# A change to a kernel

A Trainium2 kernel in raw Bass. Each change is traced through the code before it is run; then its result is given, and at the end why.

## The inputs

From the reference program:

~~~python
kernel_name = 'mk_adaln_d1_jaxref_r8_2f5bc7'
~~~

The reference program's inputs, by name, type and shape:

~~~text
L0_attn_x: float32 [16, 256, 128]
L0_attn_W_DQ: float32 [128, 32]
L0_attn_W_UQ: float32 [32, 128]
L0_attn_W_QR: float32 [32, 64]
L0_attn_W_DKV: float32 [128, 32]
L0_attn_W_UK: float32 [32, 128]
L0_attn_W_UV: float32 [32, 128]
L0_attn_W_KR: float32 [128, 4]
L0_attn_W_O: float32 [128, 128]
L0_ffn_norm_weight: float32 [128]
L0_ffn_router_weight: float32 [8, 128]
L0_ffn_gate_up_weight: float32 [8, 704, 128]
L0_ffn_down_weight: float32 [8, 128, 352]
L0_ffn_residual_alpha: float32 []
L0_c: float32 [16, 128]
L0_wmod: float32 [128, 768]
~~~

## The kernel

This version passes the check below. Parts that the changes do not touch are left out, as marked.

~~~python
import math
import numpy as np
import concourse.bass as bass
from concourse import mybir
from contextlib import ExitStack
B, S, D = 16, 256, 128
P = 128
T = S // P
H, DH, DR, DL = 16, 8, 4, 32
DQK = DH + DR
E, HID = 8, 352
HW = 3 * P
NT = B * T
NTOK = B * S
SG = 8
STATS_AFTER = {-1: 1, 0: 2, 1: 3}
LN_EPS, RMS_EPS = 1e-5, 1e-6
SCALE = 1.0 / math.sqrt(DQK)
E_HI = float(np.exp(np.float32(80.0) * np.float32(SCALE)))
E_LO = float(np.exp(np.float32(-80.0) * np.float32(SCALE)))
RG = 4
NQ = H // RG
ROWS = DH + 4 * DR
GROUP = 32
RR = H * DR + 3 * DR
STAGES = (-3, -2, -1, 0, 1, 2, 3)
VW = 32
HALF = 16
QBLK = NTOK // P + 1
QROWS = QBLK * P
DUMMY = E * QBLK
NBLK = (2 * NTOK) // P + E - 1
EARLY = 12
FIRST = 37
assert FIRST <= (EARLY * 2 * S - E * (P - 1)) // P
PAYW = D + 3
PADID = 1 << 20
C_ID, C_UT, C_ONE, C_MASK, C_TRIG = 0, 128, 256, 384, 512
C_IOTA = C_TRIG + 2 * S
C_BASE0 = C_IOTA + E
C_IDS = C_BASE0 + E
C_BLK = C_IDS + 4 * B
C_PAD = C_BLK + 1
CW = C_PAD + PAYW
W_DQ, W_DKV, W_UQR = 0, 128, 256
W_UKV = W_UQR + H * (DH + DR)
W_KR = W_UKV + 2 * H * DH
W_O = W_KR + 3 * DR
W_R = W_O + D
W_NW = W_R + E
W_AL = W_NW + 1
W_CT = W_AL + 1
WW = W_CT + B
F_Q, F_R = 0, 128
F_K = F_R + RR
F_V = F_K + 128
FW = F_V + 128
def adaln_kernel(nc, x, consts, wsmall, wmod, gup, down, out):
    fp32, bf16 = mybir.dt.float32, mybir.dt.bfloat16
    i32, u32 = mybir.dt.int32, mybir.dt.uint32
    ALU, ACT, AX = mybir.AluOpType, mybir.ActivationFunctionType, mybir.AxisListType
    queue = nc.dram_tensor("queue", [(DUMMY + 1) * P, PAYW], fp32).ap()
    ydram = nc.dram_tensor("ydram", [2 * NTOK, D], fp32).ap()
    qdram = nc.dram_tensor("qdram", [2, ROWS, RG, NQ, S], fp32).ap()
    kdram = nc.dram_tensor("kdram", [2, ROWS, RG, NQ, S], fp32).ap()
    modrow = nc.dram_tensor("modrow", [B, 4 * D], fp32).ap()
    ctx = ExitStack()
    with ctx:
        def sb(name, shape, dt=fp32):
            return ctx.enter_context(nc.sbuf_tensor(name, shape, dt))
        def sem(name):
            return ctx.enter_context(nc.semaphore(name))
# ... lines 73 to 95 left out
        alpha = sb("alpha", [P, 1])
        bc = sb("bc", [P, 2, 3 * D])
        xn = sb("xn", [P, T * D])
        hT = sb("hT", [P, 2, S])
        cont = sb("cont", [P, 2, 2, S])
        rope = sb("rope", [RR, 2, 2, S])
        stq = sb("stq", [P, 2, NQ, S])
        stk = sb("stk", [P, 2, NQ, S])
        va = sb("va", [P, 2, T, H * VW])
        pt = sb("pt", [P, NQ, RG, 2 * S])
        ot = sb("ot", [P, 2, S])
        rden = sb("rden", [P, T * H])
        at = sb("at", [P, T, H * DH])
        aTs = sb("aTs", [P, S])
        wog = sb("wog", [P, D])
# ... lines 111 to 137 left out
        SC = ctx.enter_context(nc.psum_tensor("SC", [P, RG, 512], fp32))
        OB, FA, FB, BK = (ctx.enter_context(nc.psum_tensor(n, [P, 512], fp32)) for n in ("OB", "FA", "FB", "BK"))
        ident = cst[:, C_ID:C_ID + P]
        names = """cst_in x_in0 x_in ws_in wm_in w_in bc_in0 bc_in1 modrow_out dummy_out
            z_va z_half bf_ready fold_done fold_ready st6_ready shift1_ready mv1_ready rstd1_ready
            sil_ready mod_done modt_ready
            mod_step mrow_ready sign_ready stat_step base_init
            xn_ready xT_done hT_ready cont_done rope_done v_done cont_ready rope_ready v_ready stq0 stq1 stk0 stk1
            sc_done exp_done clip_done pv_done o_ready ot_done rden_ready norm_done at_done ats_ready wog_ready
            wo_done x2_ready st2_ready mv2_ready ve2_ready rstd2_ready t1_ready h2_ready h2t_done h2ts_ready
            ss_ready ve3_ready rstd3_ready pl_ready root3_ready cols_ready own_ready lg_done lg_ready mx_ready mi_ready
            oh_ready tot_ready dif_ready ex_ready rank_done pos_ready bank_free pd_ready w_ready
            den_ready q_out k_out dest_ready c0_ready id_ready scat0 scat1""".split()
        s = {n: sem(n) for n in names}
        stq_in, stk_in = [s["stq0"], s["stq1"]], [s["stk0"], s["stk1"]]
        bc_in, scat = [s["bc_in0"], s["bc_in1"]], [s["scat0"], s["scat1"]]
        DMA = 16
        def need(eng, sm, value):
            if isinstance(value, int) and value <= 0:
                return
            eng.wait_ge(sm, value)
        def apart(eng):
            eng.wait_ge(s["cst_in"], DMA)
        def schedule(emit):
            for i in range(-3, B):
                emit(i, *[0 <= i - behind < B for behind in STAGES])
        def batches(i):
            return [i - behind for behind in STAGES]
        def par(b):
            return b % 2
        def half(b):
            return b // 2
        def xtile(b, t=0, n=T):
            return slice((b * T + t) * D, (b * T + t + n) * D)
        def col(b):
            return slice(b, b + 1)
        NE1 = E - 1
        XBUF = 12
        DEEP = 3
# ... lines 177 to 193 left out
        ysb = sb("ysb", [P, XBUF, D])
        gba = stq[:, :, :, :].rearrange("p a j n -> p (a j n)").rearrange("p (b d) -> p b d", d=D)
        NCH = 8
        TCH = NT // NCH
        ybuf = [pt[:, 2 * n:2 * n + 2, :, :].rearrange("p j i c -> p (j i c)") for n in range(2)]
        GUB, XP, YP = (SC[:, 0:2, :], SC[:, 2:4, :]), FA, OB
        names2 = """table_step table_ready pad_ready padded z_wgu wgu_ready gba_in xt_done xts_ready gu_done
            sg_ready hid_ready y_done y_ready yin0 yin1 yin2 yin3 yin4 yin5 yin6 yin7
            sum1 sum2 sum3 out_done""".split()
        s.update({n: sem(n) for n in names2})
        xb_in = [sem(f"xb_in{n}") for n in range(XBUF)]
        yscat = [sem(f"yscat{n}") for n in range(XBUF)]
        def slot(b):
            return b % XBUF
        def uses(b):
            return b // XBUF
        REGS = 4
        def listed(b, kind):
            j, part = (b, 0) if b < FIRST else (b - FIRST, 1)
            return bi[j:j + 1, part, kind:kind + 1]
        def expert_registers(eng):
            experts = [eng.alloc_register(f"expert{n}") for n in range(REGS)]
            def load(b):
                if b >= NBLK:
                    return
                if b in (0, FIRST):
                    need(eng, s["table_ready"], 1 + (b == FIRST))
                eng.reg_load([experts[b % REGS]], listed(b, 0))
            def expert(b):
                return nc.snap(experts[b % REGS]).with_bounds(min_val=0, max_val=E - 1)
            return load, expert
        block = ctx.enter_context(nc.Block())
        @block.sync
        def _(sp):
            xv = x.rearrange("b (t p) d -> p (b t) d", p=P)
            xs = xall[:, :].rearrange("p (n d) -> p n d", d=D)
            sp.dma_start(xs[:, 0:8, :], xv[:, 0:8, :]).then_inc(s["x_in0"], DMA)
            sp.dma_start(ws[:, :], wsmall).then_inc(s["ws_in"], DMA)
            sp.dma_start(wm[:, :], wmod).then_inc(s["wm_in"], DMA)
            sp.dma_start(cst[:, :], consts).then_inc(s["cst_in"], DMA)
            for n in range(1, 4):
                sp.dma_start(xs[:, 8 * n:8 * n + 8, :], xv[:, 8 * n:8 * n + 8, :]).then_inc(s["x_in"], DMA)
            sp.wait_ge(s["mrow_ready"], 1)
            sp.dma_start(modrow, mrow[:, :]).then_inc(s["modrow_out"], DMA)
            sp.wait_ge(s["cst_in"], DMA)
            sp.dma_start(queue[DUMMY * P:(DUMMY + 1) * P, :], cst[:, C_PAD:C_PAD + PAYW]).then_inc(s["dummy_out"], DMA)
            sp.wait_ge(s["modrow_out"], DMA)
            def load_bc(a):
                apart(sp)
                need(sp, s["h2_ready"], a - 1)
                src = modrow[col(a), 0:3 * D].to_broadcast([P, 3 * D])
                sp.dma_start(bc[:, par(a), :], src).then_inc(bc_in[par(a)], DMA)
            def section(dram, f, first, rows):
                return dram[par(f)][first:first + rows].rearrange("r i j n -> (r i j) n")
            def keys_out(f):
                need(sp, s["cont_ready"], f + 1)
                need(sp, stk_in[par(f)], half(f) * (DMA * RG))
                sp.dma_start(section(kdram, f, 0, DH), cont[:, par(f), 1, :]).then_inc(s["k_out"], DMA)
                need(sp, s["rope_ready"], f + 1)
                for c in range(2):
                    rows = kdram[par(f)][DH + 2 * DR * c:DH + 2 * DR * (c + 1)].rearrange("r i j n -> r (i j) n")
                    src = rope[H * DR + DR * c:H * DR + DR * c + 2 * DR, par(f), c:c + 1, :]
                    sp.dma_start(rows, src.to_broadcast([2 * DR, H, S])).then_inc(s["k_out"], DMA)
            def queries_out(f):
                need(sp, stq_in[par(f)], half(f) * (DMA * RG))
                sp.dma_start(section(qdram, f, 0, DH), cont[:, par(f), 0, :]).then_inc(s["q_out"], DMA)
                for n in range(2):
                    rows = section(qdram, f, DH + 2 * DR * n, 2 * DR).rearrange("(c p) n -> p c n", c=2)
                    sp.dma_start(rows, rope[0:H * DR, par(f), :, :]).then_inc(s["q_out"], DMA)
            def stack(dram, dst, arrived, written, f):
                need(sp, s[written], 3 * DMA * (f + 1))
                need(sp, s["sc_done"], NQ * f - NQ)
                for i in range(RG):
                    sp.dma_start(dst[GROUP * i:GROUP * i + ROWS, par(f), :, :], dram[par(f)][:, i])\
                      .then_inc(arrived[par(f)], DMA)
            def emit(i, pre, front, vproj, attn, back, norm, route):
                g, f, v, a, r, u, q = batches(i)
                if vproj:
                    stack(kdram, stk, stk_in, "k_out", v)
                    stack(qdram, stq, stq_in, "q_out", v)
                if front:
                    keys_out(f)
                if attn and a < B - 1:
                    load_bc(a)
                if front:
                    queries_out(f)
                if i == B - 2:
                    sp.dma_start(gu[:, :], gup).then_inc(s["w_in"], DMA)
                    sp.dma_start(dn[:, :], down).then_inc(s["w_in"], DMA)
            schedule(emit)
            def load(b):
                _, rows = nc.values_load_multi_w_load_instructions(
                    listed(b, 1), engines=[mybir.EngineType.SP], min_val=0, max_val=DUMMY * P)
                need(sp, yscat[slot(b)], uses(b) * DMA)
                sp.dma_start(xb[:, slot(b), :], queue[bass.ds(rows[0], P), :]).then_inc(xb_in[slot(b)], DMA)
            def pad(e):
                _, rows = nc.values_load_multi_w_load_instructions(
                    padi[0:1, e:e + 1], engines=[mybir.EngineType.SP], min_val=0, max_val=DUMMY * P - P)
                sp.dma_start(queue[bass.ds(rows[0], P), :], cst[:, C_PAD:C_PAD + PAYW]).then_inc(s["padded"], DMA)
            def queues_begun():
                sp.wait_ge(scat[0], EARLY // 2 * 4 * DMA)
                sp.wait_ge(scat[1], EARLY // 2 * 4 * DMA)
            def queues_written():
                sp.wait_ge(scat[0], B // 2 * 4 * DMA)
                sp.wait_ge(scat[1], B // 2 * 4 * DMA)
                sp.wait_ge(s["dummy_out"], DMA)
                sp.wait_ge(s["padded"], E * DMA)
            sp.wait_ge(s["table_ready"], 1)
            queues_begun()
            for b in range(3):
                load(b)
            load_bc(B - 1)
            for b in range(3, 22):
                load(b)
            sp.wait_ge(s["pad_ready"], 1)
            for e in range(E):
                load(22 + e)
                pad(e)
            for b in range(22 + E, FIRST):
                load(b)
            sp.wait_ge(s["sc_done"], NQ * B)
            gb_rows = modrow[:, 3 * D:4 * D].rearrange("(o b) d -> o b d", o=1)
            sp.dma_start(gba[:, :, :], gb_rows.to_broadcast([P, B, D])).then_inc(s["gba_in"], DMA)
            sp.wait_ge(s["table_ready"], 2)
            queues_written()
# ... lines 319 to 335 left out
        def _(pe):
# ... lines 337 to 342 left out
            pe.wait_ge(s["cst_in"], DMA)
            def fold():
                pe.wait_ge(s["ws_in"], DMA)
                mm(FA[:, 0:F_K - 3 * DR], ws[0:DL, W_DQ:W_DQ + P], ws[0:DL, W_UQR:W_UKV], start=True, stop=True)
                mm(FB[:, 0:2 * H * DH], ws[0:DL, W_DKV:W_DKV + P], ws[0:DL, W_UKV:W_KR], start=True, stop=True)\
                    .then_inc(s["fold_done"], 1)
            fold()
            def scores(a, j):
                if j == 0:
                    need(pe, stq_in[par(a)], (half(a) + 1) * (DMA * RG))
                    need(pe, stk_in[par(a)], (half(a) + 1) * (DMA * RG))
                need(pe, s["exp_done"], NQ * a + j)
                for kt in range(T):
                    for i in range(RG):
                        at_ = slice(GROUP * i, GROUP * i + ROWS)
                        last = mm(SC[:, i, kt * S:S + kt * P], stk[at_, par(a), j, kt * P:(kt + 1) * P],
                                  stq[at_, par(a), j, kt * P:S], start=True, stop=True)
                last.then_inc(s["sc_done"], 1)
            def modulation_left():
                pe.wait_ge(s["modt_ready"], 1)
                pe.wait_ge(s["mrow_ready"], 1)
                pe.wait_ge(s["bf_ready"], 2)
            def values(a, j):
                need(pe, s["clip_done"], NQ * a + (j + 1))
                if j == 0:
                    need(pe, s["v_ready"], a + 1)
# ... lines 369 to 372 left out
                for kt in range(T):
                    for i in range(RG):
                        n = hf * (H // 2) + g * RG + i
                        last = mm(OB[VW * i:VW * i + VW, g * S + kt * P:(g + 1) * S],
                                  va[:, par(a), kt, n * VW:(n + 1) * VW], pt[:, j, i, kt * S:S + kt * P],
                                  start=(kt == 0 and hf == 0), stop=(kt == 1 and hf == 1))
                last.then_inc(s["pv_done"], 1)
            def ranks(q):
                need(pe, s["tot_ready"], q + 1)
                R = FB[:, 0:3 * E]
                mm(R[:, 0:E], ut_bf[:, :], tot[:, 0:E], start=True, stop=True)
                mm(R[:, E:2 * E], ut_bf[:, :], tot[:, E:2 * E], start=True, stop=False)
                mm(R[:, E:2 * E], one_bf[:, :], tot[:, 0:E], start=False, stop=True)
                mm(R[:, 2 * E:3 * E], one_bf[:, :], tot[:, 0:E], start=True, stop=False)
                mm(R[:, 2 * E:3 * E], one_bf[:, :], tot[:, E:2 * E], start=False, stop=True)\
                    .then_inc(s["rank_done"], 1)
            def outputs_back(r):
                need(pe, s["o_ready"], r + 1)
                need(pe, s["x2_ready"], r)
                for t in range(T):
                    for n in range(2):
                        last = nc.tensor.transpose(BK[:, (2 * t + n) * P:(2 * t + n + 1) * P],
                                                   ot[:, n, t * P:(t + 1) * P], ident)
                last.then_inc(s["ot_done"], 1)
            def normed_across(u, bank):
                need(pe, s["h2_ready"], u + 1)
                need(pe, s["h2ts_ready"], u)
                for t in range(T):
                    last = nc.tensor.transpose(bank[:, t * P:(t + 1) * P], h2[:, t, :], ident)
                last.then_inc(s["h2t_done"], 1)
            def attended_across(r):
                need(pe, s["norm_done"], r + 1)
                for t in range(T):
                    last = nc.tensor.transpose(BK[:, t * P:(t + 1) * P], at[:, t, :], ident)
                last.then_inc(s["at_done"], 1)
            def logits(u):
                need(pe, s["h2ts_ready"], u + 1)
                for t in range(T):
                    last = mm(FB[:, t * E:(t + 1) * E], h2Ts[:, t * P:(t + 1) * P],
                              ws[:, W_R:W_R + E], start=True, stop=True)
                last.then_inc(s["lg_done"], 1)
            def project(r):
                need(pe, s["ats_ready"], r + 1)
                need(pe, s["wog_ready"], r + 1)
                for t in range(T):
                    last = mm(BK[:, S + t * D:S + (t + 1) * D], aTs[:, t * P:(t + 1) * P], wog[:, :],
                              start=True, stop=True)
                last.then_inc(s["wo_done"], 1)
            def across(b):
                need(pe, xb_in[slot(b)], (uses(b) + 1) * DMA)
                need(pe, s["xts_ready"], b)
                if b == 0:
                    need(pe, s["h2ts_ready"], B - 2)
                nc.tensor.transpose(XP[:, 0:P], xb[:, slot(b), 0:D], ident).then_inc(s["xt_done"], 1)
            def emit(i, pre, front, vproj, attn, back, norm, route):
                g, f, v, a, r, u, q = batches(i)
                if front:
                    if i == -2:
                        pe.wait_ge(s["fold_ready"], 1)
                    need(pe, s["xn_ready"], f + 1)
                    need(pe, s["cont_ready"], f)
                    need(pe, s["h2ts_ready"], q + 1)
                    for t in range(T):
# ... lines 436 to 474 left out
                if norm:
                    if front:
                        need(pe, s["cont_ready"], f + 1)
                    normed_across(u, FA)
                if attn:
                    values(a, 0)
                if back:
                    attended_across(r)
                if attn:
                    scores(a, 3)
                if norm:
                    if vproj:
                        need(pe, s["v_ready"], v + 1)
                    else:
                        need(pe, s["bank_free"], q + 1)
                    logits(u)
                if back:
                    project(r)
                if attn:
                    values(a, 1)
            schedule(emit)
            load_expert, expert = expert_registers(pe)
            def gate_up(b):
                need(pe, s["wgu_ready"], b + 1)
                need(pe, s["xts_ready"], b + 1)
                need(pe, s["hid_ready"], b - 1)
                if b == 0:
                    need(pe, s["exp_done"], NQ * B)
                for n in range(2):
                    for c in range(3):
                        last = mm(GUB[b % 2][:, n, c * P:(c + 1) * P], wgu[:, b % 2, n, c * P:(c + 1) * P],
                                  xTs[:, b % DEEP, :], start=True, stop=True)
                last.then_inc(s["gu_done"], 1)
            def down_(b):
                need(pe, s["hid_ready"], b + 1)
                need(pe, s["y_ready"], b)
                if b == 0:
                    need(pe, s["o_ready"], B)
                e = expert(b)
                for n in range(3):
                    last = mm(YP[:, 0:D], hidT[:, b % DEEP, n * P:(n + 1) * P],
                              dn[:, bass.ds(e * (3 * D) + n * D, D)], start=(n == 0), stop=(n == 2))
                last.then_inc(s["y_done"], 1)
# ... lines 518 to 549 left out
                if n + 3 < NBLK:
                    across(n + 3)
                if n >= 1:
                    down_(n - 1)
                last_batches(n)
                load_expert(n + 2)
        @block.scalar
        def _(act):
            af = nc.scalar.activation
            act.wait_ge(s["ws_in"], DMA)
            af(scT[:, :], ws[:, W_CT:W_CT + B], ACT.Silu).then_inc(s["sil_ready"], 1)
            def exps(a, j):
                need(act, s["sc_done"], NQ * a + (j + 1))
                need(act, s["pv_done"], NQ * a + (j - 3))
                af(pt[:, j, :, 0:S + P], SC[:, :, 0:S + P], ACT.Exp, scale=SCALE).then_inc(s["exp_done"], 1)
            def copy_out(r):
                need(act, s["pv_done"], NQ * r + NQ)
                need(act, s["ot_done"], r)
                af(ot[:, :, :].rearrange("p g n -> p (g n)"), OB[:, :], ACT.Copy).then_inc(s["o_ready"], 1)
            def normalise(g):
                groups = {0: 1, SG // T: 2, SG // T + 2: NT // SG}
                if g in groups:
                    act.wait_ge(s["shift1_ready"], groups[g])
                need(act, s["xT_done"], g)
                for t in range(T):
                    cols = slice(g * T + t, g * T + t + 1)
                    last = af(xn[:, t * D:(t + 1) * D], xall[:, xtile(g, t, 1)], ACT.Identity,
                              scale=rstd1[:, cols], bias=shift1[:, cols])
                last.then_inc(s["xn_ready"], 1)
            def odds(q):
                need(act, s["dif_ready"], q + 1)
                af(ex[:, par(q), :], dif[:, par(q), :], ACT.Exp).then_inc(s["ex_ready"], 1)
            def squares(u):
                need(act, s["h2_ready"], u + 1)
                need(act, s["ve3_ready"], u)
                for t in range(T):
                    need(act, s["ss_ready"], 2 * u + t)
                    af(sqj[:, :], h2[:, t, :], ACT.Square, scale=D ** -0.5, accum_out=ss[:, t:t + 1])\
                        .then_inc(s["ss_ready"], 1)
            def normed_in(u, bank):
                need(act, s["h2t_done"], u + 1)
                need(act, s["lg_done"], u)
                af(h2Ts[:, :], bank[:, 0:S], ACT.Copy).then_inc(s["h2ts_ready"], 1)
            def attended_in(r):
                need(act, s["at_done"], r + 1)
                need(act, s["wo_done"], r)
                af(aTs[:, :], BK[:, 0:S], ACT.Copy).then_inc(s["ats_ready"], 1)
            def queue_rows(u):
                need(act, s["rstd3_ready"], u + 1)
                need(act, scat[par(u)], half(u) * (DMA * 4))
                for t in range(T):
                    last = af(pl[:, par(u), t, :, 0:D], h2[:, t:t + 1, :].to_broadcast([P, 2, D]), ACT.Copy,
                              scale=rstd3[:, t:t + 1])
                last.then_inc(s["pl_ready"], 1)
            load_expert, expert = expert_registers(act)
            def scaled(b):
                need(act, s["gu_done"], b - 1)
                af(wgu[:, b % 2, :, 0:HID],
                   gu[:, bass.ds(expert(b) * (2 * HID), 2 * HID)].rearrange("p (n h) -> p n h", n=2), ACT.Copy,
                   scale=ws[:, W_NW:W_NW + 1]).then_inc(s["wgu_ready"], 1)
            def gates(b):
                need(act, s["gu_done"], b + 1)
                need(act, s["hid_ready"], b - 1)
                af(sg[:, b % 2, :], GUB[b % 2][:, 0, 0:HW], ACT.Silu).then_inc(s["sg_ready"], 1)
            def emit(i, pre, front, vproj, attn, back, norm, route):
                g, f, v, a, r, u, q = batches(i)
                if front:
                    if i == -2:
                        act.wait_ge(s["modt_ready"], 1)
                    need(act, s["xT_done"], f + 1)
                    need(act, s["v_done"], f - 1)
                    af(hT[:, par(f), :], FA[:, 0:S], ACT.Identity, scale=ca1T[:, col(f)], bias=saT[:, col(f)])\
                        .then_inc(s["hT_ready"], 1)
                if attn:
                    exps(a, 0)
                if pre:
                    normalise(g)
                if back:
                    copy_out(r)
                if attn:
                    exps(a, 1)
                if front:
                    need(act, s["cont_done"], f + 1)
                    need(act, s["q_out"], 3 * DMA * (f - 1))
                    need(act, s["k_out"], 3 * DMA * (f - 1))
                    af(cont[:, par(f), :, :].rearrange("p c n -> p (c n)"), FA[:, :], ACT.Copy)\
                        .then_inc(s["cont_ready"], 1)
                if route:
                    odds(q)
                if norm:
                    squares(u)
                if attn:
                    exps(a, 2)
                if vproj:
                    if i == -1:
                        act.wait_ge(s["z_va"], 2)
                    need(act, s["v_done"], v + 1)
                    need(act, s["pv_done"], NQ * v - NQ)
                    for hf in range(2):
                        cols = slice(hf * (H // 2) * VW, (hf + 1) * (H // 2) * VW)
                        dst = va[:, par(v), :, cols].rearrange("p t (h w) -> p t h w", w=VW)
                        last = af(dst[:, :, :, hf * HALF:hf * HALF + DH],
                                  FB[:, 0:S].rearrange("p (t f h v) -> p t f h v", t=T, f=2, v=DH)[:, :, hf], ACT.Copy)
                    last.then_inc(s["v_ready"], 1)
                if norm:
                    normed_in(u, FA)
                if a == B - 1:
                    act.wait_ge(s["w_in"], 2 * DMA)
                    act.wait_ge(s["z_wgu"], 1)
                    load_expert(0)
                    load_expert(1)
                    scaled(0)
                if back:
                    attended_in(r)
                if a == B - 1:
                    scaled(1)
                if attn:
                    exps(a, 3)
                if norm:
                    queue_rows(u)
# ... lines 670 to 695 left out
        def _(dve):
            V = nc.vector
# ... lines 698 to 723 left out
            dve.wait_ge(s["fold_done"], 1)
            cp(wf[:, F_Q:F_K - 3 * DR], FA[:, 0:F_K - 3 * DR])
            cp(wf[:, F_K - 3 * DR:F_K], ws[:, W_KR:W_KR + 3 * DR])
            cp(wf[:, F_K:FW], FB[:, 0:2 * H * DH])
            ts(ws[:, W_R:W_R + E], ws[:, W_R:W_R + E], ws[:, W_NW:W_NW + 1], None, ALU.mult)\
                .then_inc(s["fold_ready"], 1)
# ... lines 730 to 738 left out
            for src, dst in ((0, 0), (3, 3)):
# ... lines 740 to 747 left out
                stt(out=mrow[:, dst * D:(dst + 1) * D], in0=mabs[:, :], scalar=0.5, in1=msgn[:, :],
                    op0=ALU.max, op1=ALU.mult).then_inc(s["mod_step" if dst == 0 else "mrow_ready"], 1)
                step += 3
            def clip(a, j):
                need(dve, s["exp_done"], NQ * a + (j + 1))
                diag = pt[:, j, :, :].rearrange("p i (n c) -> p (i n) c", c=2 * P)[:, :, 0:P]
                mask = cst[:, C_MASK:C_MASK + P].rearrange("p (o c) -> p o c", o=1).to_broadcast([P, 2 * RG, P])
                stt(out=diag, in0=diag, scalar=E_LO, in1=mask, op0=ALU.max, op1=ALU.min)
                off = pt[:, j, :, P:2 * P]
                ts(off, off, E_LO, E_HI, ALU.max, ALU.min).then_inc(s["clip_done"], 1)
            def residual(u):
                need(dve, s["ve2_ready"], u)
                need(dve, s["wo_done"], u + 1)
                tt(xall[:, xtile(u)], BK[:, S:S + T * D], xall[:, xtile(u)], ALU.add).then_inc(s["x2_ready"], 1)
            def second_stats(u):
                need(dve, s["x2_ready"], u + 1)
                for t in range(T):
                    last = V.bn_stats(st2[:, t, :], xall[:, xtile(u, t, 1)])
                last.then_inc(s["st2_ready"], 1)
                need(dve, s["st2_ready"], u + 1)
                for t in range(T):
                    last = V.bn_aggr(mv2[:, t, :], st2[:, t, :])
                last.then_inc(s["mv2_ready"], 1)
            def centre(u):
                need(dve, s["mv2_ready"], u + 1)
                need(dve, bc_in[par(u)], (half(u) + 1) * DMA)
                for t in range(T):
                    last = stt(out=t1[:, t, :], in0=xall[:, xtile(u, t, 1)], scalar=mv2[:, t, 0:1],
                               in1=bc[:, par(u), D:2 * D], op0=ALU.subtract, op1=ALU.mult)
                last.then_inc(s["t1_ready"], 1)
            def modulate(u):
                need(dve, s["t1_ready"], u + 1)
                need(dve, s["rstd2_ready"], u + 1)
                need(dve, s["pl_ready"], u)
                for t in range(T):
                    last = stt(out=h2[:, t, :], in0=t1[:, t, :], scalar=rstd2[:, t:t + 1],
                               in1=bc[:, par(u), 2 * D:3 * D], op0=ALU.mult, op1=ALU.add)
                last.then_inc(s["h2_ready"], 1)
            def choose(u):
                need(dve, s["lg_done"], u + 1)
# ... lines 788 to 805 left out
            def places(q):
                need(dve, s["rank_done"], q + 1)
                rank = FB[:, 0:3 * E]
                tt(pos[:, :, :], rank[:, 0:T * E].rearrange("p (t e) -> p t e", e=E),
                   base[:, :].rearrange("p (o e) -> p o e", o=1).to_broadcast([P, T, E]), ALU.add)\
                    .then_inc(s["pos_ready"], 1)
            def counts(q):
                need(dve, s["pos_ready"], q + 1)
                tt(base[:, :], FB[:, 2 * E:3 * E], base[:, :], ALU.add).then_inc(s["bank_free"], 1)
            def margins(q):
                need(dve, s["ex_ready"], q - 1)
                need(dve, s["rstd3_ready"], q + 1)
                need(dve, s["mx_ready"], q + 1)
                for t in range(T):
                    last = stt(out=dif[:, par(q), t:t + 1], in0=mx[:, t, 1:2], scalar=mx[:, t, 0:1],
                               in1=rstd3[:, t:t + 1], op0=ALU.subtract, op1=ALU.mult)
                last.then_inc(s["dif_ready"], 1)
            def own_places(q):
                need(dve, s["oh_ready"], q + 1)
                tt(pd[:, :, :, :], oh[:, par(q), :, :, :],
                   pos[:, :, :].rearrange("p t (o e) -> p t o e", o=1).to_broadcast([P, T, 2, E]), ALU.mult)\
                    .then_inc(s["pd_ready"], 1)
            heads = BK[:, :].rearrange("p (m w) -> p m w", w=HALF)
            def sums(r):
                need(dve, s["ot_done"], r + 1)
                need(dve, s["at_done"], r)
                V.reciprocal(rden[:, :], heads[:, :, DH]).then_inc(s["rden_ready"], 1)
            def attended(r):
                need(dve, s["rden_ready"], r + 1)
                tt(at[:, :, :].rearrange("p t (m w) -> p (t m) w", w=DH), heads[:, :, 0:DH],
                   rden[:, :].rearrange("p (m o) -> p m o", o=1).to_broadcast([P, T * H, DH]), ALU.mult)\
                    .then_inc(s["norm_done"], 1)
            def shares(q):
                need(dve, s["ex_ready"], q + 1)
                ts(den[:, :], ex[:, par(q), :], 1.0, None, ALU.add).then_inc(s["den_ready"], 1)
            def weights(q):
                need(dve, s["cols_ready"], q)
                need(dve, s["den_ready"], q + 1)
                V.reciprocal(wts[:, :, 0], den[:, :]).then_inc(s["c0_ready"], 1)
                need(dve, s["pd_ready"], q + 1)
                need(dve, scat[par(q)], half(q) * (DMA * 4))
                with nc.allow_low_precision(reason="whole numbers of rows, written as integers"):
                    V.tensor_reduce(dest[:, par(q), :], pd[:, :, :, :].rearrange("p t k e -> p (t k) e"),
                                    AX.X, ALU.add).then_inc(s["dest_ready"], 1)
                need(dve, s["c0_ready"], q + 1)
                tt(wts[:, :, 1], ex[:, par(q), :], wts[:, :, 0], ALU.mult)\
                    .then_inc(s["w_ready"], 1)
            steps = [0]
            def chain(ins):
                steps[0] += 1
                ins.then_inc(s["table_step"], 1)
                dve.wait_ge(s["table_step"], steps[0])
            J = cst[:, C_BLK:C_BLK + 1]
            def block_ends():
                chain(V.tensor_tensor_scan(bend[:, :], cst[:, C_ONE:C_ONE + E], nbf[:, :], 0.0, ALU.mult, ALU.add))
                chain(ts(wrow[:, :], nbf[:, :], -1.0, float(QBLK), ALU.mult, ALU.add))
            def block_experts():
                chain(ts(ge[:, :], bend[:, :], J, None, ALU.is_le))
                chain(V.tensor_reduce(bf_[:, 0:1], ge[:, 0:NE1], AX.X, ALU.add))
            def block_rows():
                chain(tt(gw[:, :], ge[:, 0:NE1], wrow[:, 0:NE1], ALU.mult))
                chain(V.tensor_reduce(bf_[:, 1:2], gw[:, :], AX.X, ALU.add))
            def first_counts():
                dve.wait_ge(s["bank_free"], EARLY)
                chain(tt(cnti[:, :], base[:, :], cst[:, C_BASE0:C_BASE0 + E], ALU.subtract))
            def first_blocks():
                chain(ts(cnti[:, :], cnti[:, :], P.bit_length() - 1, None, ALU.arith_shift_right))
                chain(cp(nbf[:, :], cnti[:, :]))
            def first_table():
                cp(bi[:, 0, 0:1], bf_[:, 0:1])
                ts(bi[:, 0, 1:2], bf_[:, 1:2], J, float(P), ALU.add, ALU.mult).then_inc(s["table_ready"], 1)
            def first_done():
                chain(ts(ends[:, :], bend[:, :], float(FIRST), None, ALU.min))
                cp(done[:, 0:1], ends[:, 0:1])
                chain(tt(done[:, 1:E], ends[:, 1:E], ends[:, 0:NE1], ALU.subtract))
            def left_counts():
                chain(ts(cnti[:, :], cnt[:, :], float(P - 1), None, ALU.add))
                chain(ts(cnti[:, :], cnti[:, :], P.bit_length() - 1, None, ALU.arith_shift_right))
            def left_blocks():
                chain(cp(nbf[:, :], cnti[:, :]))
                chain(tt(nbf[:, :], nbf[:, :], done[:, :], ALU.subtract))
            def left_weights():
                chain(tt(ends[:, 0:NE1], done[:, 1:E], done[:, 0:NE1], ALU.subtract))
                chain(tt(wrow[:, 0:NE1], wrow[:, 0:NE1], ends[:, 0:NE1], ALU.add))
            def left_rows():
                chain(ts(bf_[:, 1:2], bf_[:, 1:2], done[:, 0:1], J, ALU.add, ALU.add))
                chain(ts(bf_[:, 2:3], bf_[:, 1:2], -1.0, float(DUMMY), ALU.mult, ALU.add))
            def left_table():
                chain(stt(out=bf_[:, 3:4], in0=bf_[:, 2:3], scalar=ge[:, NE1:E], in1=bf_[:, 1:2],
                          op0=ALU.mult, op1=ALU.add))
                cp(bi[:, 1, 0:1], bf_[:, 0:1])
                ts(bi[:, 1, 1:2], bf_[:, 3:4], float(P), None, ALU.mult).then_inc(s["table_ready"], 1)
            def taken(b):
                need(dve, s["xt_done"], b + 1)
                need(dve, s["gu_done"], b - DEEP + 1)
                cp(xTs[:, b % DEEP, :], XP[:, 0:P]).then_inc(s["xts_ready"], 1)
                need(dve, yscat[slot(b)], uses(b) * DMA)
                ts(ysb[:, slot(b), :], xb[:, slot(b), 0:D], xb[:, slot(b), D + 2:D + 3], None, ALU.mult)\
                    .then_inc(s["own_ready"], 1)
            def emit(i, pre, front, vproj, attn, back, norm, route):
                g, f, v, a, r, u, q = batches(i)
                if norm:
                    residual(u)
                if back:
                    clip(r, 3)
                if norm:
                    second_stats(u)
                if route:
                    places(q)
                if norm:
                    centre(u)
                if route:
                    counts(q)
                if attn:
                    clip(a, 0)
                if q == EARLY - 1:
                    first_counts()
                if norm:
                    modulate(u)
                if route:
                    margins(q)
                if front:
                    need(dve, s["rope_done"], f + 1)
                    need(dve, s["q_out"], 3 * DMA * (f - 1))
                    need(dve, s["k_out"], 3 * DMA * (f - 1))
                    tt(rope[:, par(f), :, :], FB[0:RR, 0:S].rearrange("p (o n) -> p o n", o=1).to_broadcast([RR, 2, S]),
                       cst[0:RR, C_TRIG:C_TRIG + 2 * S].rearrange("p (c n) -> p c n", c=2), ALU.mult)\
                        .then_inc(s["rope_ready"], 1)
                if q == EARLY - 1:
                    first_blocks()
                if route:
                    own_places(q)
                if back:
                    sums(r)
                if q == EARLY - 1:
                    block_ends()
                if route:
                    shares(q)
                if back:
                    attended(r)
                if q == EARLY - 1:
                    block_experts()
                if route:
                    weights(q)
                if attn:
                    clip(a, 1)
                if q == EARLY - 1:
                    block_rows()
                if attn:
                    clip(a, 2)
                if q == EARLY - 1:
                    first_table()
                if norm:
                    choose(u)
                if i in STATS_AFTER:
                    dve.wait_ge(s["x_in"], 3 * DMA)
                    stats(STATS_AFTER[i])
            schedule(emit)
            def hidden(b):
                need(dve, s["sg_ready"], b + 1)
                need(dve, s["y_done"], b - DEEP + 1)
                tt(hidT[:, b % DEEP, :], sg[:, b % 2, :], GUB[b % 2][:, 1, 0:HW], ALU.mult).then_inc(s["hid_ready"], 1)
            def weighted(b):
                need(dve, s["y_done"], b + 1)
                need(dve, s["own_ready"], b + 1)
                stt(out=ysb[:, slot(b), :], in0=YP[:, 0:D], scalar=xb[:, slot(b), D:D + 1],
                    in1=ysb[:, slot(b), :], op0=ALU.mult, op1=ALU.add).then_inc(s["y_ready"], 1)
# ... lines 973 to 1059 left out
        def _(pool):
            G = nc.gpsimd
# ... lines 1062 to 1066 left out
            def finish_stats(m):
                grp = slice(m * SG, (m + 1) * SG)
                pool.wait_ge(s["mv1_ready"], m + 1)
                G.tensor_tensor(rstd1[:, grp], var1[:, grp], mhalf[:, 0:SG], ALU.pow).then_inc(s["rstd1_ready"], 1)
                pool.wait_ge(s["rstd1_ready"], m + 1)
                G.tensor_tensor(shift1[:, grp], nmean1[:, grp], rstd1[:, grp], ALU.mult)\
                    .then_inc(s["shift1_ready"], 1)
# ... lines 1074 to 1083 left out
            def second_root(u):
                need(pool, s["mv2_ready"], u + 1)
                G.tensor_tensor(ve2[:, :], mv2[:, :, 1], epst[:, 0:T], ALU.add).then_inc(s["ve2_ready"], 1)
                need(pool, s["ve2_ready"], u + 1)
                need(pool, s["h2_ready"], u)
                G.tensor_tensor(rstd2[:, :], ve2[:, :], mhalf[:, 0:T], ALU.pow).then_inc(s["rstd2_ready"], 1)
            def gated_projection(r):
                need(pool, bc_in[par(r)], (half(r) + 1) * DMA)
                need(pool, s["wo_done"], r)
                G.tensor_tensor(wog[:, :], ws[:, W_O:W_O + D], bc[:, par(r), 0:D], ALU.mult)\
                    .then_inc(s["wog_ready"], 1)
            def result_rows(q):
                need(pool, s["pl_ready"], q + 1)
                ids = cst[:, C_IDS + 2 * T * q:C_IDS + 2 * T * (q + 1)]
                G.tensor_copy(pl[:, par(q), :, :, D + 1].bitcast(i32),
                              ids.bitcast(i32).rearrange("p (t k) -> p t k", k=2)).then_inc(s["id_ready"], 1)
            def third_root(u):
                need(pool, s["ss_ready"], 2 * u + 2)
# ... lines 1102 to 1112 left out
            def shares_of(q):
                need(pool, s["w_ready"], q + 1)
                need(pool, s["root3_ready"], q + 1)
                G.tensor_tensor(pl[:, par(q), :, :, D], wts[:, :, :],
                                alpha[:, :].rearrange("p (t k) -> p t k", t=1).to_broadcast([P, T, 2]), ALU.mult)
                own = root3[:, par(q), :].rearrange("p (t k) -> p t k", k=1).to_broadcast([P, T, 2])
                G.tensor_tensor(pl[:, par(q), :, :, D + 2], wts[:, :, :], own, ALU.mult)\
                    .then_inc(s["cols_ready"], 1)
            def send(q, n):
                if n == 0:
                    shares_of(q)
                    need(pool, s["dest_ready"], q + 1)
                    need(pool, s["id_ready"], q + 1)
                    need(pool, s["cols_ready"], q + 1)
                G.indirect_dma_start(queue, bass.IndirectOffsetOnAxis(dest[:, par(q), n:n + 1], 0),
                                     pl[:, par(q), n // 2, n % 2, :], None).then_inc(scat[par(q)], DMA)
            def emit(i, pre, front, vproj, attn, back, norm, route):
                g, f, v, a, r, u, q = batches(i)
                sent = 0 <= q - 1
                if norm:
                    second_root(u)
                if sent:
                    send(q - 1, 2)
                if back:
                    gated_projection(r)
                if sent:
                    send(q - 1, 3)
                if route:
                    result_rows(q)
                if norm:
                    third_root(u)
                if route:
                    send(q, 0)
                    send(q, 1)
                if i in STATS_AFTER:
                    finish_stats(STATS_AFTER[i])
# ... lines 1149 to 1151 left out
            def results_out(b):
                need(pool, s["y_ready"], b + 1)
                pool.reg_add(bound, below, 1)
                G.indirect_dma_start(ydram, bass.IndirectOffsetOnAxis(xb[:, slot(b), D + 1:D + 2].bitcast(u32), 0),
                                     ysb[:, slot(b), :], None, bounds_check=bound, oob_is_err=False)\
                 .then_inc(yscat[slot(b)], DMA)
            def odds(q):
                need(pool, s["dif_ready"], q + 1)
                G.tensor_tensor(ex[:, par(q), :], ebase[:, :], dif[:, par(q), :], ALU.pow).then_inc(s["ex_ready"], 1)
            def roots(n):
                if n == 2:
                    third_root(14)
                if n == 5:
                    second_root(15)
                if n == 9:
                    third_root(15)
# ... lines 1168 to 1219 left out
def host_layout(a):
    w = np.zeros((P, WW), np.float32)
    def grouped(m, rows):
        return m.reshape(DL, NQ, RG, rows).transpose(0, 3, 2, 1).reshape(DL, H * rows)
    w[0:DL, W_DQ:W_DQ + D] = a["L0_attn_W_DQ"].T
# ... lines 1225 to 1241 left out
def kernel(**inputs):
# ... lines 1243 to 1249 left out
    args = [nc.dram_tensor(n, v.shape, mybir.dt.float32, kind="ExternalInput").ap() for n, v in arrays.items()]
    out = nc.dram_tensor("out", (B, S, D), mybir.dt.float32, kind="ExternalOutput").ap()
# ... lines 1252 to 1255 left out
~~~

## The check

Each version is built for the chip and then run in the instruction-level simulator with its race detector on. The run must end, and the outputs must be finite and agree with the reference within bounds. A version can fail by a data race, a semaphore race, a deadlock, NaN or inf, wrong values, a read of memory that it has not written, or a refusal by the build. The simulator fills memory that was never written with NaN and refuses most reads of bytes that still belong to an earlier tile.

## Change 1, to the kernel above

~~~diff
--- before.py
+++ after.py
@@ -222,6 +222,29 @@
             def expert(b):
                 return nc.snap(experts[b % REGS]).with_bounds(min_val=0, max_val=E - 1)
             return load, expert
+        def section(dram, f, first, rows):
+            return dram[par(f)][first:first + rows].rearrange("r i j n -> (r i j) n")
+        def keys_out(eng, f):
+            need(eng, s["cont_ready"], f + 1)
+            need(eng, stk_in[par(f)], half(f) * (DMA * RG))
+            eng.dma_start(section(kdram, f, 0, DH), cont[:, par(f), 1, :]).then_inc(s["k_out"], DMA)
+            need(eng, s["rope_ready"], f + 1)
+            for c in range(2):
+                rows = kdram[par(f)][DH + 2 * DR * c:DH + 2 * DR * (c + 1)].rearrange("r i j n -> r (i j) n")
+                src = rope[H * DR + DR * c:H * DR + DR * c + 2 * DR, par(f), c:c + 1, :]
+                eng.dma_start(rows, src.to_broadcast([2 * DR, H, S])).then_inc(s["k_out"], DMA)
+        def queries_out(eng, f):
+            need(eng, stq_in[par(f)], half(f) * (DMA * RG))
+            eng.dma_start(section(qdram, f, 0, DH), cont[:, par(f), 0, :]).then_inc(s["q_out"], DMA)
+            for n in range(2):
+                rows = section(qdram, f, DH + 2 * DR * n, 2 * DR).rearrange("(c p) n -> p c n", c=2)
+                eng.dma_start(rows, rope[0:H * DR, par(f), :, :]).then_inc(s["q_out"], DMA)
+        def stack(eng, dram, dst, arrived, written, f):
+            need(eng, s[written], 3 * DMA * (f + 1))
+            need(eng, s["sc_done"], NQ * f - NQ)
+            for i in range(RG):
+                eng.dma_start(dst[GROUP * i:GROUP * i + ROWS, par(f), :, :], dram[par(f)][:, i])\
+                  .then_inc(arrived[par(f)], DMA)
         block = ctx.enter_context(nc.Block())
         @block.sync
         def _(sp):
@@ -237,46 +260,16 @@
             sp.dma_start(modrow, mrow[:, :]).then_inc(s["modrow_out"], DMA)
             sp.wait_ge(s["cst_in"], DMA)
             sp.dma_start(queue[DUMMY * P:(DUMMY + 1) * P, :], cst[:, C_PAD:C_PAD + PAYW]).then_inc(s["dummy_out"], DMA)
-            sp.wait_ge(s["modrow_out"], DMA)
-            def load_bc(a):
-                apart(sp)
-                need(sp, s["h2_ready"], a - 1)
-                src = modrow[col(a), 0:3 * D].to_broadcast([P, 3 * D])
-                sp.dma_start(bc[:, par(a), :], src).then_inc(bc_in[par(a)], DMA)
-            def section(dram, f, first, rows):
-                return dram[par(f)][first:first + rows].rearrange("r i j n -> (r i j) n")
-            def keys_out(f):
-                need(sp, s["cont_ready"], f + 1)
-                need(sp, stk_in[par(f)], half(f) * (DMA * RG))
-                sp.dma_start(section(kdram, f, 0, DH), cont[:, par(f), 1, :]).then_inc(s["k_out"], DMA)
-                need(sp, s["rope_ready"], f + 1)
-                for c in range(2):
-                    rows = kdram[par(f)][DH + 2 * DR * c:DH + 2 * DR * (c + 1)].rearrange("r i j n -> r (i j) n")
-                    src = rope[H * DR + DR * c:H * DR + DR * c + 2 * DR, par(f), c:c + 1, :]
-                    sp.dma_start(rows, src.to_broadcast([2 * DR, H, S])).then_inc(s["k_out"], DMA)
-            def queries_out(f):
-                need(sp, stq_in[par(f)], half(f) * (DMA * RG))
-                sp.dma_start(section(qdram, f, 0, DH), cont[:, par(f), 0, :]).then_inc(s["q_out"], DMA)
-                for n in range(2):
-                    rows = section(qdram, f, DH + 2 * DR * n, 2 * DR).rearrange("(c p) n -> p c n", c=2)
-                    sp.dma_start(rows, rope[0:H * DR, par(f), :, :]).then_inc(s["q_out"], DMA)
-            def stack(dram, dst, arrived, written, f):
-                need(sp, s[written], 3 * DMA * (f + 1))
-                need(sp, s["sc_done"], NQ * f - NQ)
-                for i in range(RG):
-                    sp.dma_start(dst[GROUP * i:GROUP * i + ROWS, par(f), :, :], dram[par(f)][:, i])\
-                      .then_inc(arrived[par(f)], DMA)
             def emit(i, pre, front, vproj, attn, back, norm, route):
                 g, f, v, a, r, u, q = batches(i)
                 if vproj:
-                    stack(kdram, stk, stk_in, "k_out", v)
-                    stack(qdram, stq, stq_in, "q_out", v)
+                    stack(sp, kdram, stk, stk_in, "k_out", v)
+                    if v > 0:
+                        stack(sp, qdram, stq, stq_in, "q_out", v)
                 if front:
-                    keys_out(f)
-                if attn and a < B - 1:
-                    load_bc(a)
-                if front:
-                    queries_out(f)
+                    keys_out(sp, f)
+                    if f > 0:
+                        queries_out(sp, f)
                 if i == B - 2:
                     sp.dma_start(gu[:, :], gup).then_inc(s["w_in"], DMA)
                     sp.dma_start(dn[:, :], down).then_inc(s["w_in"], DMA)
@@ -302,7 +295,6 @@
             queues_begun()
             for b in range(3):
                 load(b)
-            load_bc(B - 1)
             for b in range(3, 22):
                 load(b)
             sp.wait_ge(s["pad_ready"], 1)
@@ -556,6 +548,14 @@
         @block.scalar
         def _(act):
             af = nc.scalar.activation
+            def load_bc(a):
+                if a == 0:
+                    apart(act)
+                    act.wait_ge(s["modrow_out"], DMA)
+                need(act, s["h2_ready"], a - 1)
+                need(act, s["wog_ready"], a - 1)
+                src = modrow[col(a), 0:3 * D].to_broadcast([P, 3 * D])
+                act.dma_start(bc[:, par(a), :], src).then_inc(bc_in[par(a)], DMA)
             act.wait_ge(s["ws_in"], DMA)
             af(scT[:, :], ws[:, W_CT:W_CT + B], ACT.Silu).then_inc(s["sil_ready"], 1)
             def exps(a, j):
@@ -634,10 +634,16 @@
                     need(act, s["k_out"], 3 * DMA * (f - 1))
                     af(cont[:, par(f), :, :].rearrange("p c n -> p (c n)"), FA[:, :], ACT.Copy)\
                         .then_inc(s["cont_ready"], 1)
+                if f == 0:
+                    act.wait_ge(s["cont_ready"], 1)
+                    act.wait_ge(s["rope_ready"], 1)
+                    queries_out(act, f)
                 if route:
                     odds(q)
                 if norm:
                     squares(u)
+                if attn:
+                    load_bc(a)
                 if attn:
                     exps(a, 2)
                 if vproj:
@@ -651,6 +657,8 @@
                         last = af(dst[:, :, :, hf * HALF:hf * HALF + DH],
                                   FB[:, 0:S].rearrange("p (t f h v) -> p t f h v", t=T, f=2, v=DH)[:, :, hf], ACT.Copy)
                     last.then_inc(s["v_ready"], 1)
+                if v == 0:
+                    stack(act, qdram, stq, stq_in, "q_out", v)
                 if norm:
                     normed_in(u, FA)
                 if a == B - 1:
~~~

### Trace

1. Hunks in order.
- Lines 222 on: `section`, `keys_out`, `queries_out` and `stack` leave the sync block, and the last three gain an `eng` argument. Buffers: `kdram`, `qdram`, `cont`, `rope`, `stk`, `stq`. Semaphores: `k_out`, `q_out`, `stk_in`, `stq_in`.
- Sync block: the `modrow_out` wait and `load_bc` go. `stack` of queries runs only for `v > 0`, and `queries_out` only for `f > 0`.
- Sync tail: `load_bc(B - 1)` goes.
- Scalar block: a new `load_bc` with waits on `h2_ready` and `wog_ready`. It writes `bc` and increments `bc_in`.
- Scalar `emit`: `queries_out(act, 0)` at f == 0, `load_bc(a)` before `exps(a, 2)`, and `stack(act, qdram, ...)` at v == 0.

2. Stage numbers. With STAGES (-3..3), trip i has g=i+3, f=i+2, v=i+1, a=i, r=i-1, u=i-2, q=i-3. So f=0 is trip -2. Trip -1 has f=1 and v=0. Trip 0 has f=2, v=1, a=0. Trip 15 has a=15.

3. New names. `section`, `keys_out`, `queries_out` and `stack` sit at kernel scope, before both blocks, and use `par`, `half`, `need` and `kdram`, all defined earlier. The scalar queue may issue plain DMAs: the Trainium skill's DMA page puts DMAs from SP and ACT on the same hardware generation path. No dtype is cast. The operands are those of the earlier sync calls. Legal.

4. Is `bc` overwritten too early? `load_bc(a)` overwrites what batch a-2 used. Its readers are `centre(a-2)` and `modulate(a-2)` on VectorE, and `gated_projection(a-2)` on the Pool engine. `need(act, s["h2_ready"], a - 1)` covers the first two, since `modulate` waits on `t1_ready`. `need(act, s["wog_ready"], a - 1)` covers the third. For a=2 these are 1 and 1; for a=15 they are 14 and 14. Closed by those two lines.

5. Can `load_bc` block scalar for ever? At trip a, `squares(u)` with u=a-2 already waits `h2_ready` a-1, so that wait adds nothing. `wog_ready` a-1 comes from `gated_projection(a-2)` in Pool trip a-1, which needs `bc_in` of a-2, issued two trips before, and `wo_done` a-2. No dependence on trip a. For a=0, `modrow_out` follows `mrow_ready`, which precedes the whole attention loop on sync. No cycle. `bc_in` has one increment per use of a parity, and the next use waits for the readers, so its counts stay separate.

6. Does the removed `modrow_out` wait leave the `gba` load from `modrow` unordered? Sync reaches it after `sp.wait_ge(s["sc_done"], NQ*B)`. Scalar waits `modrow_out` at a=0 before `exps(0, 2)`, whose `exp_done` precedes later scores (`need(pe, s["exp_done"], NQ * a + j)`). The order holds by chain.

7. Does scalar's `queries_out(act, 0)` read finished data? It waits `cont_ready` 1 on its own activation and `rope_ready` 1 from VectorE. Both sources are complete; the `stq_in` need is 0. Could `rope_ready` 1 depend on later scalar work? The printed rope step at f=0 needs `rope_done` 1, and its `q_out` and `k_out` needs are negative. Part of PE's `emit` is left out, so the producer of `rope_done` is unseen, but no printed line leads back.

8. Is `q_out` still counted safely? Each batch gives three DMAs, 48 counts. The original sync order was `queries_out(0)` in trip -2, then in trip -1 `stack(qdram, ..., 0)`, which waits `q_out` >= 48, and only then `queries_out(1)`. That wait kept batch 1's counts from starting before batch 0's were in.

In the new code sync skips both for batch 0. In trip -1 sync runs `stack(sp, kdram, ..., 0)`, waiting `k_out` 48, then `keys_out(sp, 1)`, waiting `cont_ready` 2 and `rope_ready` 2, then `queries_out(sp, 1)`, whose `stq_in[1]` need is 0. None of these is a `q_out` wait.

9. Could `cont_ready` 2 or `rope_ready` 2 imply batch 0's queries have landed? Scalar's `cont` step at f=1 has `need(act, s["q_out"], 3 * DMA * (f - 1))`, which is 0 and returns at once. The rope step's need is the same 0. `k_out` concerns other DMAs. Scalar issues `queries_out(0)` before the trip -1 activation, but issuing is not completion, and the DMA page says DMAs on one or several queues are not ordered by issue.

So batch 1's three DMAs from sync may be in flight with batch 0's three from scalar, all incrementing `q_out`.

10. Which wait suffers? Scalar in trip -1, after `v_ready`, runs `stack(act, qdram, stq, stq_in, "q_out", 0)` with wait `q_out` >= 48. That can be met by, say, 32 counts from batch 0 and 16 from batch 1. The DMA page warns of exactly this arithmetic when in-flight DMAs share a semaphore. The `q_out` 48 wait on VectorE at f=2 (trip 0) has the same ambiguity. No printed line orders batch 1's increments after the wait; sync reaches them on `cont_ready` 2, which scalar signals before that very wait.

The consequence would be a read of `qdram[0]` not ordered with its writes.

11. Remaining places. `stq_in[0]` takes counts from scalar (batch 0) and sync (batch 2). Sync's `stack` for 2 waits `sc_done` 4, after PE waited `stq_in[0]` 64, so it is separated. Sync's `stack` for queries of v=1 waits `q_out` 96 before `queries_out(2)`, so exactly batches 0 and 1 are counted. `k_out` keeps its old sync order. Only the boundary between batches 0 and 1 is open.

12. Weighing. `bc`, `modrow` and `stq_in` close. The hand-over of `q_out` between two issuing queues does not: a wait for 48 can be met by different sets of increments, and this follows from the ordering on every schedule. Timing alone may make batch 0 land first, so values may come out right, but the detector should object. The unordered `qdram` read is a secondary result of the same fault. The forecast is a semaphore race on `q_out` around trip -1.

Verdict before the run: it fails with a semaphore race (chance of passing: 9 in 100).

### Result

The version failed with a semaphore race.

~~~text
SemaphoreRace: SP (I-78) increments semaphore 182:q_out from 48 to 64 and is not ordered after Activation (I-6319)'s wait for it >= 48, which can be met by Activation (I-6304) (incremented it to 16), Activation (I-6305) (incremented it to 32), Activation (I-6306) (incremented it to 48) and also by Activation (I-6305) (incremented it to 32), Activation (I-6306) (incremented it to 48) and this update: on hardware the wait may pass after either.
~~~

## Trying a fix

Steps 8 to 10 found this. I-6304 to I-6306 are the scalar queue's batch 0 queries; SP's I-78 is one of batch 1's. The repair can order batch 1's increments after those counted; a `q_out` wait on sync before `queries_out(sp, 1)` protects every reader of 48.

~~~diff
--- before.py
+++ after.py
@@ -270,4 +270,5 @@
                     keys_out(sp, f)
                     if f > 0:
+                        need(sp, s["q_out"], 3 * DMA * f)
                         queries_out(sp, f)
                 if i == B - 2:
~~~

At f = 1 the wait is for 48, which only batch 0's three DMAs can supply, so batch 1's increments follow them. From f = 2 it repeats the count that `stack` already awaited. Scalar issues batch 0's queries before it signals `cont_ready` 2, which sync awaits first, so no cycle arises. The counts of `stq_in` and `bc_in` stay separated. The remaining risk is a second fault around the moved `bc` loads, or in left-out lines. Chance of passing: 88 in 100.

The patched version passed the check.

The run confirms that waiting for 48 before batch 1's queries removes the race, and that no second fault shows in the simulator; the patched version was not run on a chip. The patch cures the fault. It gives up the overlap of batch 0's query writes with batch 1's, which the kernel before the change did not have either. From f = 2 the wait adds no order. A separate semaphore for batch 0's three DMAs would be another cure, if the waits for batch 0 moved to it and the later counts of `q_out` dropped by 48.

## Why change 1 failed

An increment that a wait did not count is safe when it is ordered after that wait, or after the increments that the wait counted; here it was neither. The DMA page of the Trainium skill warns of this arithmetic for DMAs in flight that share a semaphore. Before the change, sync's own `stack(qdram, stq, stq_in, "q_out", v)` supplied the second order. By that page, a chip could pass scalar's wait early and load `stq` from rows of `qdram[0]` not yet written.

The trace in hindsight. Steps 8 to 10 decided it, and they hold: the lost wait on sync, the zero needs at f = 1 and a scalar wait that a mixture can meet.

Step 10 lists VectorE's wait for 48 at f = 2. Scalar's `need(act, s["q_out"], 3 * DMA * (f - 1))` has the same ambiguity, and the one wait on sync closes both. It also makes scalar's wait for 48 a sound guard of the `qdram` read that step 10 calls a consequence.

Step 7 leaves the producer of `rope_done` on left-out lines. The patched version keeps the `bc` and `modrow` waits of steps 4 to 6 as they were and passes, which bears them out, in the simulator only.

To carry over. When part of a DMA stream that counts on one semaphore moves to another issuing queue, check which wait on the old queue kept the next batch's increments back, and whether the moved wait can now be met by that batch.
